# A change to a kernel

A Trainium2 kernel in raw Bass. Each change is traced through the code before it is run; then its result is given, and at the end why.

## The inputs

From the reference program:

~~~python
kernel_name = 'mk_cond_seq_d2_seqx_r8_a44a9b'
~~~

The reference program's inputs, by name, type and shape:

~~~text
x: float32 [16, 128, 128]
cond_1024: float32 [16, 128]
mask_BxS_bk1: bool [16, 128]
L0_cond_norm1_w: float32 [128]
L0_cond_film1_w: float32 [128, 256]
L0_cond_film1_b: float32 [256]
L0_cond_q_w: float32 [128, 128]
L0_cond_q_b: float32 [128]
L0_cond_k_w: float32 [128, 128]
L0_cond_k_b: float32 [128]
L0_cond_v_w: float32 [128, 128]
L0_cond_v_b: float32 [128]
L0_cond_proj_w: float32 [128, 128]
L0_cond_proj_b: float32 [128]
L0_cond_norm2_w: float32 [128]
L0_cond_film2_w: float32 [128, 256]
L0_cond_film2_b: float32 [256]
L0_cond_mlp_w1: float32 [128, 512]
L0_cond_mlp_b1: float32 [512]
L0_cond_mlp_w2: float32 [512, 128]
L0_cond_mlp_b2: float32 [128]
L1_cond_qkv_w: float32 [384, 128]
L1_cond_qkv_b: float32 [384]
L1_cond_proj_w: float32 [128, 128]
L1_cond_proj_b: float32 [128]
L1_cond_fc1_w: float32 [512, 128]
L1_cond_fc1_b: float32 [512]
L1_cond_fc2_w: float32 [128, 512]
L1_cond_fc2_b: float32 [128]
L1_cond_ada_w: float32 [768, 128]
L1_cond_ada_b: float32 [768]
~~~

## The kernel

This version passes the check below. Parts that the changes do not touch are left out, as marked.

~~~python
from contextlib import ExitStack
import concourse.bass as bass
from concourse import mybir
F32 = mybir.dt.float32
F32R = mybir.dt.float32r
BF16 = mybir.dt.bfloat16
I32 = mybir.dt.int32
ALU = mybir.AluOpType
ACT = mybir.ActivationFunctionType
AX = mybir.AxisListType
B, N, C = 16, 128, 128
H, HD = 16, 8
F = 4 * C
FC = F // C
# ... lines 15 to 23 stand in the diff
W_AT, _n = {}, 0
for _name, _size in _W:
    W_AT[_name] = _n
# ... lines 27 to 34 left out
def build(nc, x, weights, rows, mask, gates, out):
    with ExitStack() as ctx:
        def sb(name, shape, dt=F32):
            return ctx.enter_context(nc.sbuf_tensor(name, shape, dt))
        def sem(name):
            return ctx.enter_context(nc.semaphore(name))
        W = sb("W", [128, W_ALL])
        R = sb("R", [128, R_ALL])
        xs = sb("xs", [N, B, C])
        xb = sb("xb", [N, B, C])
        agg = sb("agg", [N, G, 2])
        mean = sb("mean", [N, 2, B])
        rstd = sb("rstd", [N, 4, B])
# ... lines 48 to 55 stand in the diff
        hT = [sb(f"hT{u}", [C, G, N]) for u in range(2)]
        scale = sb("scale", [C, 4, B])
        shift = sb("shift", [C, 4, B])
# ... lines 59 to 67 left out
        hid = [sb(f"hid{u}", [128, FC, G, N]) for u in range(2)]
# ... lines 69 to 84 left out
        xc = [sb(f"xc{u}", [N, C]) for u in range(4)]
        hc = [sb(f"hc{u}", [C, G, N]) for u in range(2)]
        q_sb, k_sb = pT0
        q_pad = sb("q_pad", [128, 4, B, N])
        k_pad = sb("k_pad", [128, 4, B, N])
        vx = [sb(f"vx{u}", [N, G, 8 * 64]) for u in range(2)]
        nm = [sb(f"nm{u}", [N, 16]) for u in range(2)]
        nmT = [sb(f"nmT{u}", [16, N]) for u in range(2)]
        pT = [shared[:, 4 * u:4 * u + 4] for u in range(2)]
        oT = [sb(f"oT{u}", [128, 2, N]) for u in range(2)]
        rden = [sb(f"rden{u}", [N, 16]) for u in range(2)]
        on = [sb(f"on{u}", [N, 16, HD]) for u in range(2)]
        onT = [sb(f"onT{u}", [C, N]) for u in range(2)]
        attn = [sb(f"attn{u}", [N, C]) for u in range(2)]
        gated = [sb(f"gated{u}", [N, C]) for u in range(2)]
        ps = ctx.enter_context(nc.psum_tensor("ps", [128, 8, 512], F32))
        def bank(i):
            return ps[:, i, :].rearrange("p (g n) -> p g n", g=G)
        def w(name, size=C, at=0):
            a = W_AT[name] + at
            return W[:, a:a + size]
# ... lines 106 to 108 left out
        def col(name, j):
            return w(name, 1, j)
        COL = {"q_b": 0, "k_b": 1, "v_b": 2, "n1": 3, "n2": 4, "film1": 5, "film2": 7, "mlp_b1": 9}
        COL1 = {"ada": 0, "v_b": 6, "fc1": 7, "q_b": 11, "k_b": 12}
        names = """x_in0 x_in1 x_in2 x_in3 w_film w_attn0 w_ada w_mlp0 w_block1 rows_in mask_in mask_rin gate_out gate_in y_out
            ident_ok half_ok spare_ok stats_ok film_mm film_one film_ok silu_e silu_one silu_ok
            ada_mm ada_ok gate_ok  wvp_mm wvp_ok bias_ok bcol_ok pbias_ok pad_zero aug_ok aug_out aug_in maskb_ok c_vinit
            a_pow a_xn a_xb a_T a_h a_Q a_K a_V a_qT a_kT a_v a_S a_max a_exp a_PT a_pT a_PV a_rden a_res
# ... lines 117 to 128 stand in the diff
        @block.sync
        def _(sp):
            sp.dma_start(xs[:, 0:G], x[:, 0:G]).then_inc(s["x_in0"], 16)
            for n, (a, b) in enumerate((("q", "x_end"), ("ada", "q1"), ("mlp1", "m_end"), ("q1", None))):
                a, b = W_AT[a], W_AT[b] if b else W_ALL
                sp.dma_start(W[:, a:b], weights[:, a:b]).then_inc(s[("w_attn0", "w_ada", "w_mlp0", "w_block1")[n]], 16)
# ... lines 135 to 141 left out
            for k, (to, at) in enumerate(((q_pad, MASK_ROW), (k_pad, MASK_ROW), (k_pad, MAX_ROW))):
                sp.dma_start(to[at:128:TILE].rearrange("r t b n -> r t (b n)"),
                             aug_rows[k].rearrange("b n -> (b n)").partition_broadcast(4).unsqueeze(1)
                             .broadcast_to((4, 4, B * N))).then_inc(s["aug_in"], 16)
            sp.wait_ge(s["gate_ok"], 1)
            sp.dma_start(gates, gate_rows[:].rearrange("b g c -> b (g c)")).then_inc(s["gate_out"], 16)
            sp.wait_ge(s["gate_out"], 16)
# ... lines 149 to 157 stand in the diff
            def spread_k(g):
                sp.wait_ge(s["c_k"], g + 1)
                spread(k_pad, k_sb, g, "c_ks")
            def shift(b):
                sp.wait_ge(s["c_nm"], b + 1)
                sp.dma_start(q_pad[MAX_ROW:128:TILE, :, b], nmT[b % 2][:]).then_inc(s["c_nms" + "01"[b % 2]], 16)
# ... lines 164 to 174 stand in the diff
            sp.wait_ge(s["y_out"], 5 * 16)
        @block.tensor
        def _(pe):
            mm = nc.tensor.matmul
            def transposes(dst, src, signal):
                for j in range(G):
                    ins = nc.tensor.transpose(dst[:, j], src[:, j], ident[:])
# ... lines 182 to 194 left out
            def a_scores(g):
# ... lines 196 to 198 left out
                for j in range(G):
                    ins = mm(bank(4 + 3 * u)[:, j], qT[u][:, j], kT[u][:, j], start=True, stop=True, skip_group_check=True)
# ... lines 201 to 205 left out
            def a_weighted(g):
# ... lines 207 to 209 left out
                for j in range(G):
                    ins = mm(bank(6)[:, j], pT0[g % 2][:, j], v0[g % 2][:, j], start=True, stop=True, skip_group_check=True)
                ins.then_inc(s["a_PV"], 1)
            def m_norm(p, g, t_bank):
                pe.wait_ge(s[p + "xn"], g + 1)
# ... lines 215 to 242 stand in the diff
            def project_k(g):
                mm(ps[:, K_BANK[g], :], w("k1"), hc[g % 2][:], start=True, stop=True).then_inc(s["c_K"], 1)
            def project_v(g):
                for j in range(G):
# ... lines 247 to 354 stand in the diff
                         start=(j == 0), stop=True, skip_group_check=True)
            ins.then_inc(s["film_mm"], 1)
# ... lines 357 to 359 left out
            mm(ps[:, 6, 0:C], w("vt"), w("proj"), start=True, stop=True).then_inc(s["wvp_mm"], 1)
# ... lines 361 to 367 left out
            for g in range(3):
# ... lines 369 to 376 left out
                if g == 2:
                    m_norm("b_", 0, 4)
# ... lines 379 to 385 stand in the diff
            pe.wait_ge(s["w_ada"], 16)
            pe.wait_ge(s["silu_ok"], 1)
            for n, j in enumerate((1, 4, 0, 3)):
                ins = mm(ps[:, 7, B * n:B * n + B], w("ada", C, C * j), silu[:], start=(n == 0), stop=True,
                         skip_group_check=True)
            for n, j in enumerate((2, 5)):
                mm(ps[0:B, 7, C * n + C:C * n + 2 * C], silu[:], w("ada", C, C * j), start=False, stop=True,
                   skip_group_check=True)
            pe.wait_ge(s["w_block1"], 16)
# ... lines 395 to 445 stand in the diff
            act.dma_start(W[:, 0:W_AT["q"]], weights[:, 0:W_AT["q"]]).then_inc(s["w_film"], 16)
            act.dma_start(R[:, :], rows.partition_broadcast(128)).then_inc(s["rows_in"], 16)
# ... lines 448 to 450 left out
            a(cond_e[:], w("cond", B), ACT.Exp, scale=-1.0).then_inc(s["silu_e"], 1)
            def affine(p, g, k, src):
                act.wait_ge(s[p + "T"], g + 1)
                for j in range(G):
                    b = G * g + j
                    ins = a(hT[g % 2][:, j], src[:, j], ACT.Identity, bias=shift[:, k, b:b + 1],
                            scale=scale[:, k, b:b + 1])
                ins.then_inc(s[p + "h"], 1)
# ... lines 459 to 476 left out
            for g in range(1, 4):
                a_kv(g)
                if g < 3:
                    affine("a_", g + 1, 0, bank(0))
# ... lines 481 to 507 stand in the diff
                v = ps[:, V_BANK[g], :].rearrange("n (a k d) -> n a k d", k=2, d=HD)
                slots = vx[g % 2][:].rearrange("n b (a z) -> n (b a) z", z=64)
# ... lines 510 to 584 stand in the diff
            v.memset(half[:], -0.5).then_inc(s["half_ok"], 1)
            v.memset(spare[:], 0.0).then_inc(s["spare_ok"], 1)
            v.memset(q_pad[:].rearrange("p t b n -> p (t b n)"), 0.0).then_inc(s["pad_zero"], 1)
            def statistics(k, g):
# ... lines 589 to 604 left out
                else:
                    v.tensor_copy(mean[:, 0, G * g:G * g + G], agg[:, :, 0]).then_inc(ok, 1)
                    v.tensor_scalar(ve, agg[:, :, 1], EPS, None, ALU.add).then_inc(ok, 1)
            def d_norm(g):
                dve.wait_ge(s["d_pow"], g + 1)
                if g > 1:
# ... lines 611 to 617 stand in the diff
            statistics(0, 0)
            dve.wait_ge(s["film_mm"], 1)
            for k, c in enumerate(("film1", "film2")):
                v.tensor_scalar(scale[:, k, :], ps[:, 7, 2 * B * k:2 * B * k + B], col("cols0", COL[c]), 1.0,
                                ALU.add, ALU.add).then_inc(s["film_one"], 1)
                v.tensor_scalar(shift[:, k, :], ps[:, 7, 2 * B * k + B:2 * B * k + 2 * B],
# ... lines 624 to 626 left out
                v.tensor_scalar(scale[:, k, :], scale[:, k, :], col("cols0", COL[n]), None, ALU.mult)\
# ... lines 628 to 637 left out
                v.tensor_scalar(qT[g % 2][:], bank(1), col("cols0", COL["q_b"]), C ** -0.5, ALU.add, ALU.mult)\
# ... lines 639 to 681 left out
            def b_residual(g):
                b = G * g
                dve.wait_ge(s["b_M2"], g + 1)
                dve.wait_ge(s["b_xb"], g + 1)
                v.tensor_tensor(xs[:, b:b + G], bank(5), xb[:, b:b + G], ALU.add).then_inc(s["b_res"], 1)
                dve.wait_ge(s["b_res"], g + 1)
            def d_residual(g, j, n):
# ... lines 689 to 695 stand in the diff
                v.tensor_tensor(xs[:, b:b + n], gmul[g % 2][:, rows], xb[:, b:b + n], ALU.add).then_inc(s["d_res"], 1)
            dve.wait_ge(s["ada_mm"], 1)
            for n, j in enumerate((1, 4, 0, 3)):
                dst = scale[:, 2 + n, :] if n < 2 else shift[:, n, :]
                ins = v.tensor_scalar(dst, ps[:, 7, B * n:B * n + B], col("cols1", COL1["ada"] + j),
                                      1.0 if n < 2 else 0.0, ALU.add, ALU.add)
            ins.then_inc(s["ada_ok"], 1)
            v.tensor_tensor(gate_rows[:].rearrange("b g c -> b (g c)"), ps[0:B, 7, C:3 * C], row("gate_b", 2 * C)[0:B, :],
                            ALU.add).then_inc(s["gate_ok"], 1)
            v.tensor_tensor(pbias1[:], ps[:, 7, 3 * C:4 * C], row("proj1_b"), ALU.add).then_inc(s["pbias_ok"], 1)
            b_residual(0)
            statistics(2, 0)
            def front_q(g):
# ... lines 709 to 728 stand in the diff
                v.tensor_tensor(on[b % 2][:], o[:, :, 0:HD], rden[b % 2][:].unsqueeze(2).broadcast_to((N, 16, HD)), ALU.mult)\
# ... lines 730 to 771 stand in the diff
            d_residual(3, 0, 2)
            d_residual(3, 2, 2)
        @block.gpsimd
        def _(pool):
# ... lines 776 to 778 left out
            p.affine_select(out=ident[:], in_=ident[:], compare_op=ALU.not_equal, fill=1.0, base=0,
                            pattern=[[-1, 128]], channel_multiplier=1).then_inc(s["ident_ok"], 1)
            p.memset(aug[:, 2, :], 1.0).then_inc(s["aug_ok"], 1)
            p.memset(k_pad[:].rearrange("p t b n -> p (t b n)"), 0.0).then_inc(s["pad_zero"], 1)
            def root(k, g, signal):
# ... lines 784 to 790 stand in the diff
            def bias_add(g, bias, signal):
                b = G * g
                p.tensor_tensor(xb[:, b:b + G], xs[:, b:b + G], bias.unsqueeze(1).broadcast_to((N, G, C)), ALU.add)\
                    .then_inc(signal, 1)
            def norm(k, g, p_):
# ... lines 796 to 801 left out
                for j in range(G):
                    b = G * g + j
                    ins = p.tensor_scalar(xn[g % 2][:, j], xs[:, b], rstd[:, k, b:b + 1], 0.0, ALU.mult, ALU.add)
# ... lines 805 to 808 left out
            p.tensor_scalar(bcol[:], ident[:], 0.0, col("cols0", COL["v_b"]), ALU.mult, ALU.add).then_inc(s["bcol_ok"], 1)
# ... lines 810 to 832 left out
            p.tensor_scalar(bcol1[:], ident[:], 0.0, col("cols1", COL1["v_b"]), ALU.mult, ALU.add).then_inc(s["bcol_ok"], 1)
# ... lines 834 to 845 left out
            def front_x(b):
                pool.wait_ge(s["c_pow"], b // G + 1)
                if b > 3:
                    pool.wait_ge(s["c_Tx"], b - 3)
                p.tensor_scalar(xc[b % 4][:], xs[:, b], mean[:, 0, b:b + 1], rstd[:, 2, b:b + 1], ALU.subtract, ALU.mult)\
                    .then_inc(s["c_xc"], 1)
            def prepare(b):
                p.tensor_tensor(gtmp[:, b % 2], gate[:, b, 0, :], pbias1[:], ALU.mult).then_inc(s["c_gp"], 1)
                pool.wait_ge(s["c_gp"], b + 1)
                p.tensor_tensor(xb[:, b], xs[:, b], gtmp[:, b % 2], ALU.add).then_inc(s["c_xb"], 1)
            def residual(b):
                pool.wait_ge(s["c_at"], b + 1)
                p.tensor_tensor(gated[b % 2][:], attn[b % 2][:], gate[:, b, 0, :], ALU.mult).then_inc(s["c_ga"], 1)
                pool.wait_ge(s["c_ga"], b + 1)
                pool.wait_ge(s["c_xb"], b + 1)
                p.tensor_tensor(xs[:, b], gated[b % 2][:], xb[:, b], ALU.add).then_inc(s["c_res"], 1)
            for b in range(LEAD + 1):
                if b % G == 0:
                    root(2, b // G, s["c_pow"])
# ... lines 865 to 882 stand in the diff
                p.tensor_tensor(gtmp[:], gate[:, b:b + G, 1, :], row("fc2_b").unsqueeze(1).broadcast_to((N, G, C)),
                                ALU.mult).then_inc(s["d_gp"], 1)
# ... lines 885 to 893 stand in the diff
    import concourse.bacc as bacc
    from concourse.bass_utils import run_bass_kernel_spmd
# ... lines 896 to 930 left out
~~~

## The check

Each version is built for the chip and then run in the instruction-level simulator with its race detector on. The run must end, and the outputs must be finite and agree with the reference within bounds. A version can fail by a data race, a semaphore race, a deadlock, NaN or inf, wrong values, a read of memory that it has not written, or a refusal by the build. The simulator fills memory that was never written with NaN and refuses most reads of bytes that still belong to an earlier tile.

## Change 1, to the kernel above

~~~diff
--- before.py
+++ after.py
@@ -15,9 +15,13 @@
 G = 4
 EPS = 1e-6
 MASKED = -1e9
-MASK_ROW, MAX_ROW = HD, HD + 1
-TILE = 32
+MASK_ROW, MAX_ROW = 1, 2
+TILE, STEP = 32, 4
 LEAD = 7
+S_BANK = (0, 1, 0, 4)
+T_BANK = (2, 5, 2, 3)
+UP_BANK = (0, 2, 3, 1, 4)
+DOWN_BANK = (5, 7)
 _W = [("cond", B), ("film1", 2 * C), ("film2", 2 * C), ("cols0", 16), ("q", C), ("k", C), ("vt", C),
       ("proj", C), ("x_end", 0), ("mlp1", F), ("mlp2", F), ("m_end", 0), ("ada", 6 * C),
       ("cols1", 16), ("q1", C), ("k1", C), ("v1", C), ("proj1", C), ("fc1", F), ("fc2", F)]
@@ -48,8 +52,8 @@
         var_eps = sb("var_eps", [N, 4, B])
         mean_sq = sb("mean_sq", [N, G])
         bn = sb("bn", [N, G, 6])
-        bn_c = sb("bn_c", [N, 6])
-        agg_c = sb("agg_c", [N, 2])
+        bn_c = sb("bn_c", [N, 2, 6])
+        stat = sb("stat", [N, B, 2])
         half = sb("half", [N, B])
         ident = sb("ident", [128, 128])
         xn = [sb(f"xn{u}", [N, G, C]) for u in range(2)]
@@ -117,12 +121,11 @@
             b_pow b_xn b_xb b_T b_h b_M1 b_gelu b_M2 b_res
             c_pow c_xb c_gp c_xc c_Tx c_h c_Q c_K c_V c_q c_k c_v c_qs c_ks
             c_S c_max c_NT c_nm c_nms0 c_nms1 c_T c_exp c_PV c_oT c_T2 c_rden c_on c_T3 c_onT c_pr c_at c_ga c_res c_st
-            d_pow d_xn d_xb d_T d_h d_M1 d_gelu d_M2 d_gm d_gp d_res""".split()
+            d_var d_pow d_xn d_xb d_T d_h d_M1 d_gelu d_M2 d_gm d_gp d_res""".split()
         s = {n: sem(n) for n in names}
         PER_GROUP = 2 * G + 2
         def stats_end(k, g):
             return PER_GROUP * (G * k + g + 1)
-        UP = (2, 3, 0, 1)
         K_BANK = (7, 6, 6, 6)
         V_BANK = (4, 6, 6, 6)
         block = ctx.enter_context(nc.Block())
@@ -149,9 +152,7 @@
             sp.wait_ge(s["maskb_ok"], 1)
             sp.dma_start(gate[:], gates.rearrange("b f -> (b f)").partition_broadcast(128)).then_inc(s["gate_in"], 16)
             def spread(to, of, g, signal):
-                for r in range(4):
-                    sp.dma_start(to[TILE * r:TILE * r + HD, :, G * g:G * g + G], of[TILE * r:TILE * r + TILE])\
-                        .then_inc(s[signal], 16)
+                sp.dma_start(to[0:128:STEP, :, G * g:G * g + G], of[:]).then_inc(s[signal], 16)
             def spread_q(g):
                 sp.wait_ge(s["c_q"], g + 1)
                 spread(q_pad, q_sb, g, "c_qs")
@@ -164,11 +165,11 @@
             spread_q(0)
             spread_k(0)
             for b in range(B):
+                if b % G == 0 and b // G + 1 < B // G:
+                    spread_q(b // G + 1)
+                if b % G == 1 and b // G + 1 < B // G:
+                    spread_k(b // G + 1)
                 shift(b)
-                if b + G < B and b % G == 0:
-                    spread_q(b // G + 1)
-                if b + G < B and b % G == 1:
-                    spread_k(b // G + 1)
             for n, (b, size) in enumerate(((0, G), (G, G), (2 * G, G), (3 * G, 2), (3 * G + 2, 2))):
                 sp.wait_ge(s["d_res"], n + 1)
                 sp.dma_start(out[:, b:b + size], xs[:, b:b + size]).then_inc(s["y_out"], 16)
@@ -215,28 +216,46 @@
                 if g:
                     pe.wait_ge(s[p + "h"], g)
                 transposes(bank(t_bank), xn[g % 2], s[p + "T"])
-            def m_up(p, g, w1, h_bank, chunks=range(FC), some=slice(None)):
-                for f in chunks[some]:
-                    if f == chunks[0]:
-                        pe.wait_ge(s[p + "h"], g + 1)
+            def b_up(g):
+                for f in range(FC):
+                    if f == 0:
+                        pe.wait_ge(s["b_h"], g + 1)
                     if g:
-                        pe.wait_ge(s[p + "gelu"], FC * (g - 1) + chunks.index(f) + 1)
-                    mm(ps[:, h_bank + f, :], w(w1, C, C * f), hT[g % 2][:], start=True, stop=True).then_inc(s[p + "M1"], 1)
-            def m_down(p, g, w2, o_bank, js=range(G)):
-                pe.wait_ge(s[p + "gelu"], FC * (g + 1))
-                if p == "b_" and g:
+                        pe.wait_ge(s["b_gelu"], FC * (g - 1) + f + 1)
+                    mm(ps[:, f, :], w("mlp1", C, C * f), hT[g % 2][:], start=True, stop=True).then_inc(s["b_M1"], 1)
+            def b_down(g):
+                pe.wait_ge(s["b_gelu"], FC * (g + 1))
+                if g:
                     pe.wait_ge(s["b_res"], g)
-                if p == "d_" and g > 1:
+                for j in range(G):
+                    for f in range(FC):
+                        ins = mm(bank(5)[:, j], hid[g % 2][:, f, j], w("mlp2", C, C * f),
+                                 start=(f == 0), stop=(f == FC - 1), skip_group_check=True)
+                ins.then_inc(s["b_M2"], 1)
+            def d_up(g, f):
+                n = FC * g + f
+                pe.wait_ge(s["d_h"], g + 1)
+                if n >= len(UP_BANK):
+                    pe.wait_ge(s["d_gelu"], n - len(UP_BANK) + 1)
+                mm(ps[:, UP_BANK[n % len(UP_BANK)], :], w("fc1", C, C * f), hT[g % 2][:], start=True, stop=True)\
+                    .then_inc(s["d_M1"], 1)
+            def d_down(g, o_bank, js=range(G)):
+                pe.wait_ge(s["d_gelu"], FC * (g + 1))
+                if g > 1:
                     pe.wait_ge(s["d_gm"], g - 1)
                 for j in js:
                     for f in range(FC):
-                        ins = mm(bank(o_bank)[:, j], hid[g % 2][:, f, j], w(w2, C, C * f),
+                        ins = mm(bank(o_bank)[:, j], hid[g % 2][:, f, j], w("fc2", C, C * f),
                                  start=(f == 0), stop=(f == FC - 1), skip_group_check=True)
-                    if j == G - 1 or (p == "d_" and j == G // 2 - 1):
-                        ins.then_inc(s[p + "M2"], 1)
+                    if j % 2:
+                        ins.then_inc(s["d_M2"], 1)
             def turn_x(b):
                 pe.wait_ge(s["c_xc"], b + 1)
-                nc.tensor.transpose(ps[:, 6, N * (b % G):N * (b % G) + N], xc[b % 4][:], ident[:]).then_inc(s["c_Tx"], 1)
+                if b < LEAD + 1:
+                    dst = ps[:, 6, N * (b % G):N * (b % G) + N]
+                else:
+                    dst = ps[:, 7, 2 * N:3 * N]
+                nc.tensor.transpose(dst, xc[b % 4][:], ident[:]).then_inc(s["c_Tx"], 1)
             def project_q(g):
                 pe.wait_ge(s["c_h"], G * (g + 1))
                 mm(ps[:, 6, :], w("q1"), hc[g % 2][:], start=True, stop=True).then_inc(s["c_Q"], 1)
@@ -247,108 +266,111 @@
                     ins = mm(bank(V_BANK[g])[:, j], hc[g % 2][:, j], w("v1"), start=True, stop=True,
                              skip_group_check=True)
                 ins.then_inc(s["c_V"], 1)
-            def scores(b):
-                if b % G == 0:
-                    pe.wait_ge(s["c_qs"], 64 * (b // G + 1))
-                    pe.wait_ge(s["c_ks"], 64 * (b // G + 1))
-                if b:
-                    pe.wait_ge(s["c_max"], 2 * b)
-                if b > 1:
-                    pe.wait_ge(s["c_exp"], 2 * (b - 2) + 1)
+            def score(b, r, t, to):
+                some = slice(TILE * r, TILE * r + TILE)
+                return mm(bank(to)[:, t], q_pad[some, t, b], k_pad[some, t, b], start=True, stop=True, skip_group_check=True)
+            def score_t(b, r, t, to):
+                some = slice(TILE * r, TILE * r + TILE)
+                return mm(bank(to)[:, t], k_pad[some, t, b], q_pad[some, t, b], start=True, stop=True, skip_group_check=True)
+            def whole_scores(b):
                 for t in range(4):
                     for r in range(4):
-                        some = slice(TILE * r, TILE * r + TILE)
-                        ins = mm(bank(r)[:, t], q_pad[some, t, b], k_pad[some, t, b], start=True, stop=True,
-                                 skip_group_check=True)
-                ins.then_inc(s["c_S"], 1)
-            def scores_t(b):
-                pe.wait_ge(s["c_nms" + "01"[b % 2]], 16 * (b // 2 + 1))
-                if b + 1 < B:
-                    pe.wait_ge(s["c_max"], 2 * (b + 1) + 1)
-                else:
-                    pe.wait_ge(s["c_exp"], 2 * (b - 1) + 1)
-                if b == 0:
-                    pe.wait_ge(s["b_res"], 4)
-                    pe.wait_ge(s["c_v"], 1)
-                else:
-                    pe.wait_ge(s["c_oT"], b)
+                        ins = score(b, r, t, r)
+                        if t == 3 and r % 2:
+                            ins.then_inc(s["c_S"], 1)
+            def whole_scores_t(b, banks):
                 for t in range(4):
                     for r in range(4):
-                        some = slice(TILE * r, TILE * r + TILE)
-                        ins = mm(bank((0, 1, 4, 5)[r])[:, t], k_pad[some, t, b], q_pad[some, t, b], start=True, stop=True,
-                                 skip_group_check=True)
-                ins.then_inc(s["c_T"], 1)
+                        ins = score_t(b, r, t, banks[r])
+                        if t == 3 and r > 1:
+                            ins.then_inc(s["c_T"], 1)
+            def slot(b, e):
+                r, q = 2 * e, 2 - 2 * e
+                for t in range(4):
+                    score(b, r, t, S_BANK[r])
+                    score_t(b - 2, q, t, T_BANK[q])
+                    one = score(b, r + 1, t, S_BANK[r + 1])
+                    two = score_t(b - 2, q + 1, t, T_BANK[q + 1])
+                one.then_inc(s["c_S"], 1)
+                two.then_inc(s["c_T"], 1)
+            def shifted(b):
+                pe.wait_ge(s["c_nms" + "01"[b % 2]], 16 * (b // 2 + 1))
+            def first_slot(b):
+                if b % G == 0:
+                    pe.wait_ge(s["c_qs"], 16 * (b // G + 1))
+                    pe.wait_ge(s["c_ks"], 16 * (b // G + 1))
+                shifted(b - 2)
+                pe.wait_ge(s["c_max"], 4 * (b - 1) + (4 if b == 2 else 3))
+                if b > 2:
+                    pe.wait_ge(s["c_exp"], 4 * (b - 3) + 3)
+                if b > 3:
+                    pe.wait_ge(s["c_oT"], 2 * (b - 3))
+                slot(b, 0)
+            def second_slot(b):
+                if b == 2:
+                    pe.wait_ge(s["c_v"], 1)
+                    pe.wait_ge(s["b_res"], 4)
+                pe.wait_ge(s["c_max"], 4 * b + 1)
+                pe.wait_ge(s["c_exp"], 4 * (b - 2) + 1)
+                slot(b, 1)
             def turn_maxima(b):
-                pe.wait_ge(s["c_max"], 2 * b + 2)
-                nc.tensor.transpose(ps[0:16, 7, 3 * N:4 * N], nm[b % 2][:], ident[:]).then_inc(s["c_NT"], 1)
-            def weighted(b):
-                pe.wait_ge(s["c_exp"], 2 * b + 2)
-                pe.wait_ge(s["c_v"], b // G + 1)
+                pe.wait_ge(s["c_max"], 4 * b + 4)
+                nc.tensor.transpose(ps[0:16, 6, 3 * N:4 * N], nm[b % 2][:], ident[:]).then_inc(s["c_NT"], 1)
+            def weighted(b, e, to, at=0):
                 v = vx[b // G % 2][:, b % G].rearrange("n (e j s c) -> n e j s c", e=2, j=4, s=2)
                 p = pT[b % 2].rearrange("n (e s) j q -> n e j s q", e=2)
-                for e in range(2):
-                    for s2 in range(2):
-                        for j in range(4):
-                            ins = mm(ps[32 * j:32 * j + 32, 5, N * e:N * e + N], v[:, e, j, s2], p[:, e, j, s2],
-                                     start=(s2 == 0), stop=(s2 == 1), skip_group_check=True)
+                for s2 in range(2):
+                    for j in range(4):
+                        ins = mm(ps[32 * j:32 * j + 32, to, at:at + N], v[:, e, j, s2], p[:, e, j, s2],
+                                 start=(s2 == 0), stop=(s2 == 1), skip_group_check=True)
                 ins.then_inc(s["c_PV"], 1)
             def back_a(b):
-                pe.wait_ge(s["c_oT"], b + 1)
+                pe.wait_ge(s["c_oT"], 2 * b + 2)
                 if b:
-                    pe.wait_ge(s["c_at"], b - 1 if b < B - 2 else b)
-                    pe.wait_ge(s["c_onT"], b)
+                    pe.wait_ge(s["c_on"], b)
                 for e in range(2):
-                    ins = nc.tensor.transpose(ps[:, 7, 128 * e:128 * e + 128], oT[b % 2][:, e], ident[:])
+                    ins = nc.tensor.transpose(ps[:, 6, 128 * e:128 * e + 128], oT[b % 2][:, e], ident[:])
                 ins.then_inc(s["c_T2"], 1)
             def back_b(b):
                 pe.wait_ge(s["c_on"], b + 1)
-                nc.tensor.transpose(ps[:, 7, 2 * N:3 * N], on[b % 2][:].rearrange("n h d -> n (h d)"), ident[:]).then_inc(s["c_T3"], 1)
+                if b:
+                    pe.wait_ge(s["c_at"], b)
+                nc.tensor.transpose(ps[:, 7, N:2 * N], on[b % 2][:].rearrange("n h d -> n (h d)"), ident[:]).then_inc(s["c_T3"], 1)
             def back_c(b):
                 pe.wait_ge(s["c_onT"], b + 1)
-                pe.wait_ge(s["c_nm"], min(b + 4, B))
-                mm(ps[:, 7, 3 * N:3 * N + C], onT[b % 2][:], w("proj1"), start=True, stop=True).then_inc(s["c_pr"], 1)
-            def step(b):
-                if b < B:
-                    scores(b)
-                if b >= B:
-                    back_b(b - 3)
-                    if b == B:
-                        back_c(B - 4)
-                if 0 <= b - 2 < B:
-                    weighted(b - 2)
-                if 0 <= b - 3 < B - 3:
-                    back_b(b - 3)
-                if b and b + LEAD < B:
-                    if b % G == 1:
-                        pe.wait_ge(s["c_q"], b // G + 2)
-                    elif b % G == 2:
-                        pe.wait_ge(s["c_k"], b // G + 2)
-                    elif b % G == 3:
-                        pe.wait_ge(s["c_v"], b // G + 2)
+                mm(ps[:, 7, 0:C], onT[b % 2][:], w("proj1"), start=True, stop=True).then_inc(s["c_pr"], 1)
+            def between(b):
+                g = b - 1
+                if g % G < 3 and g // G + 1 < B // G:
+                    pe.wait_ge(s[("c_q", "c_k", "c_v")[g % G]], g // G + 2)
+                if b in (13, 15):
+                    pe.wait_ge(s["d_h"], (b - 11) // 2)
+                if b >= 4:
+                    back_a(b - 4)
+                turn_maxima(b - 1)
+                if b + LEAD < B:
+                    pe.wait_ge(s["c_h"], b + LEAD)
                     turn_x(b + LEAD)
-                if 0 <= b - 4 < B - 4:
-                    back_c(b - 4)
-                if b >= B:
-                    back_c(b - 3)
-                if b == B:
-                    m_up("d_", 0, "fc1", 0, UP, slice(0, 2))
-                if 0 <= b - 1 < B:
-                    scores_t(b - 1)
-                if 0 <= b - 2 < B:
-                    back_a(b - 2)
-                if b < B:
-                    turn_maxima(b)
-                if b % G < 3 and b // G + 1 < B // G:
-                    g = b // G + 1
-                    pe.wait_ge(s["c_h"], min(b + LEAD + 1, B))
-                    if b % G == 0:
-                        project_q(g)
-                    elif b % G == 1:
-                        pe.wait_ge(s["c_q"], g + 1)
-                        project_k(g)
-                    else:
-                        pe.wait_ge(s["c_k"], g + 1)
-                        project_v(g)
+                if b >= 5:
+                    back_c(b - 5)
+            def behind(b):
+                pe.wait_ge(s["c_max"], 4 * b + 2)
+                pe.wait_ge(s["c_exp"], 4 * (b - 2) + 2)
+                if b >= 3:
+                    pe.wait_ge(s["c_v"], (b - 3) // G + 1)
+                    weighted(b - 3, 0, 1)
+                    weighted(b - 3, 1, 3)
+                if b + LEAD < B:
+                    pe.wait_ge(s["c_h"], b + LEAD + 1)
+                if b >= 4:
+                    back_b(b - 4)
+                project(b)
+            def project(b):
+                g = b // G + 1
+                if g < B // G and b % G < 3:
+                    if b:
+                        pe.wait_ge(s["c_nm"], b)
+                    (project_q, project_k, project_v)[b % G](g)
             pe.wait_ge(s["w_film"], 16)
             for j in range(4):
                 ins = mm(ps[:, 7, B * j:B * j + B], w(("film1", "film2")[j // 2], C, C * (j % 2)), w("cond", B),
@@ -379,7 +401,7 @@
                 a_scores(g + 1)
                 a_weighted(g)
             pe.wait_ge(s["w_mlp0"], 16)
-            m_up("b_", 0, "mlp1", 0)
+            b_up(0)
             a_turn(3)
             m_norm("b_", 1, 4)
             a_weighted(3)
@@ -395,51 +417,105 @@
             pe.wait_ge(s["bcol_ok"], 2)
             mm(ps[:, 7, 3 * C:4 * C], bcol1[:], w("proj1"), start=False, stop=True, skip_group_check=True)\
                 .then_inc(s["ada_mm"], 1)
-            m_down("b_", 0, "mlp2", 5)
-            m_up("b_", 1, "mlp1", 0)
+            b_down(0)
+            b_up(1)
             m_norm("b_", 2, 4)
-            m_up("b_", 2, "mlp1", 0)
+            b_up(2)
             m_norm("b_", 3, 4)
             pe.wait_ge(s["a_res"], B)
             for b in range(G):
                 turn_x(b)
-            m_down("b_", 1, "mlp2", 5)
+            b_down(1)
             project_q(0)
             pe.wait_ge(s["pbias_ok"], 1)
             project_k(0)
-            m_up("b_", 3, "mlp1", 0)
+            b_up(3)
             project_v(0)
-            m_down("b_", 2, "mlp2", 5)
+            b_down(2)
             pe.wait_ge(s["c_q"], 1)
             for b in range(G, 2 * G):
                 turn_x(b)
-            m_down("b_", 3, "mlp2", 5)
-            pe.wait_ge(s["c_vinit"], 4)
             pe.wait_ge(s["aug_in"], 3 * 16)
             pe.wait_ge(s["b_gelu"], FC * 4)
-            for b in range(B):
-                step(b)
+            pe.wait_ge(s["c_qs"], 16)
+            pe.wait_ge(s["c_ks"], 16)
+            whole_scores(0)
+            b_down(3)
+            pe.wait_ge(s["c_vinit"], 4)
+            pe.wait_ge(s["c_k"], 1)
+            pe.wait_ge(s["c_h"], 2 * G)
+            turn_maxima(0)
+            whole_scores(1)
+            pe.wait_ge(s["c_nm"], 1)
+            project_q(1)
+            turn_x(LEAD + 1)
+            pe.wait_ge(s["c_q"], 2)
+            project(1)
+            for b in range(2, B):
+                first_slot(b)
+                between(b)
+                second_slot(b)
+                behind(b)
+                if b in (12, 14):
+                    pe.wait_ge(s["c_nm"], b)
+                    pe.wait_ge(s["c_on"], b - 3)
+                    m_norm("d_", (b - 12) // 2, 6)
+            shifted(B - 2)
+            pe.wait_ge(s["c_max"], 4 * B)
+            pe.wait_ge(s["c_exp"], 4 * (B - 2))
+            pe.wait_ge(s["c_oT"], 2 * (B - 3))
+            whole_scores_t(B - 2, (0, 5, 2, 3))
+            back_a(B - 4)
+            turn_maxima(B - 1)
+            back_c(B - 5)
             pe.wait_ge(s["c_v"], B // G)
-            m_norm("d_", 0, 6)
-            pe.wait_ge(s["c_max"], 2 * B)
-            step(B)
-            m_norm("d_", 1, 6)
-            pe.wait_ge(s["c_exp"], 2 * B - 1)
-            m_up("d_", 0, "fc1", 0, UP, slice(2, 4))
-            step(B + 1)
-            m_up("d_", 1, "fc1", 0, UP, slice(0, 2))
-            step(B + 2)
-            m_up("d_", 1, "fc1", 0, UP, slice(2, 4))
+            weighted(B - 3, 0, 1)
+            weighted(B - 3, 1, 4)
+            back_b(B - 4)
+            pe.wait_ge(s["c_exp"], 4 * (B - 2) + 3)
+            d_up(0, 0)
+            shifted(B - 1)
+            pe.wait_ge(s["c_oT"], 2 * (B - 2))
+            whole_scores_t(B - 1, (1, 4, 2, 3))
+            back_a(B - 3)
+            back_c(B - 4)
+            pe.wait_ge(s["c_exp"], 4 * (B - 1))
+            weighted(B - 2, 0, 5)
+            weighted(B - 2, 1, 5, N)
+            back_b(B - 3)
+            pe.wait_ge(s["c_exp"], 4 * (B - 1) + 1)
+            d_up(0, 1)
+            pe.wait_ge(s["c_exp"], 4 * (B - 1) + 2)
+            d_up(0, 2)
+            pe.wait_ge(s["c_exp"], 4 * B)
+            pe.wait_ge(s["c_oT"], 2 * (B - 1))
+            weighted(B - 1, 0, 5)
+            weighted(B - 1, 1, 5, N)
+            d_up(0, 3)
+            back_a(B - 2)
+            back_c(B - 3)
+            back_b(B - 2)
+            d_up(1, 0)
+            back_a(B - 1)
+            back_c(B - 2)
+            d_up(1, 1)
+            back_b(B - 1)
+            d_up(1, 2)
+            d_up(1, 3)
+            back_c(B - 1)
+            d_down(0, 5)
             m_norm("d_", 2, 6)
+            for f in range(FC):
+                d_up(2, f)
+            m_norm("d_", 3, 6)
             pe.wait_ge(s["c_at"], B)
-            m_down("d_", 0, "fc2", 7)
-            m_up("d_", 2, "fc1", 0, UP)
-            m_norm("d_", 3, 6)
-            m_down("d_", 1, "fc2", 5)
-            m_up("d_", 3, "fc1", 0, UP)
-            m_down("d_", 2, "fc2", 7)
-            m_down("d_", 3, "fc2", 5, range(2))
-            m_down("d_", 3, "fc2", 6, range(2, 4))
+            d_down(1, 7)
+            for f in range(FC):
+                d_up(3, f)
+            d_down(2, 5)
+            d_down(3, 7, range(2))
+            pe.wait_ge(s["d_h"], 4)
+            d_down(3, 6, range(2, 4))
         @block.scalar
         def _(act):
             a = nc.scalar.activation
@@ -481,27 +557,28 @@
                 else:
                     affine("b_", 0, 1, bank(4))
                 a_exp(g)
-            def gelus(p, g, func, bcols, bat, h_bank, chunks=range(FC), some=slice(None)):
-                for f in chunks[some]:
-                    act.wait_ge(s[p + "M1"], FC * g + chunks.index(f) + 1)
+            def b_gelus(g):
+                for f in range(FC):
+                    act.wait_ge(s["b_M1"], FC * g + f + 1)
                     if g > 1:
-                        act.wait_ge(s[p + "M2"], (g - 1) * (2 if p == "d_" else 1))
-                    a(hid[g % 2][:, f], bank(h_bank + f), func, bias=col(bcols, bat + f)).then_inc(s[p + "gelu"], 1)
-            gelus("b_", 0, ACT.Gelu, "cols0", COL["mlp_b1"], 0)
+                        act.wait_ge(s["b_M2"], g - 1)
+                    a(hid[g % 2][:, f], bank(f), ACT.Gelu, bias=col("cols0", COL["mlp_b1"] + f)).then_inc(s["b_gelu"], 1)
+            b_gelus(0)
             affine("b_", 1, 1, bank(4))
-            gelus("b_", 1, ACT.Gelu, "cols0", COL["mlp_b1"], 0)
+            b_gelus(1)
             affine("b_", 2, 1, bank(4))
-            gelus("b_", 2, ACT.Gelu, "cols0", COL["mlp_b1"], 0)
+            b_gelus(2)
             affine("b_", 3, 1, bank(4))
             def front_h(b):
                 act.wait_ge(s["c_Tx"], {0: G, G: LEAD + 1}.get(b, b + 1))
                 act.wait_ge(s["ada_ok"], 1)
-                a(hc[b // G % 2][:, b % G], bank(6)[:, b % G], ACT.Identity, bias=shift[:, 2, b:b + 1],
+                src = ps[:, 6, N * (b % G):N * (b % G) + N] if b < LEAD + 1 else ps[:, 7, 2 * N:3 * N]
+                a(hc[b // G % 2][:, b % G], src, ACT.Identity, bias=shift[:, 2, b:b + 1],
                   scale=scale[:, 2, b:b + 1]).then_inc(s["c_h"], 1)
             def front_k(g):
                 act.wait_ge(s["c_K"], g + 1)
                 if g:
-                    act.wait_ge(s["c_ks"], 64 * g)
+                    act.wait_ge(s["c_ks"], 16 * g)
                 a(k_sb[:], bank(K_BANK[g]), ACT.Identity, bias=col("cols1", COL1["k_b"])).then_inc(s["c_k"], 1)
             def front_v(g):
                 act.wait_ge(s["c_V"], g + 1)
@@ -510,75 +587,96 @@
                 for k in range(2):
                     ins = a(slots[:, :, 48 * k:48 * k + HD], v[:, :, k], ACT.Copy)
                 ins.then_inc(s["c_v"], 1)
-            def weights_of(b, e):
-                act.wait_ge(s["c_T"], b + 1)
-                a(pT[b % 2][:, 2 * e:2 * e + 2], ps[:, 4 * e:4 * e + 2, :].rearrange("n r (t q) -> n r t q", t=4),
-                  ACT.Exp, scale=HD ** -0.5).then_inc(s["c_exp"], 1)
+            def weights_of(b, r, of):
+                act.wait_ge(s["c_T"], 2 * b + (1 if b < B - 2 and r > 1 or r == 2 else 2))
+                a(pT[b % 2][:, r], bank(of), ACT.Exp, scale=HD ** -0.5).then_inc(s["c_exp"], 1)
             def turned_o(b):
                 act.wait_ge(s["c_T3"], b + 1)
                 if b:
                     act.wait_ge(s["c_pr"], b)
-                a(onT[b % 2][:], ps[:, 7, 2 * N:3 * N], ACT.Copy).then_inc(s["c_onT"], 1)
-            def back_o(b):
-                act.wait_ge(s["c_PV"], b + 1)
-                a(oT[b % 2][:], ps[:, 5, 0:2 * N].rearrange("p (e n) -> p e n", e=2), ACT.Copy).then_inc(s["c_oT"], 1)
+                a(onT[b % 2][:], ps[:, 7, N:2 * N], ACT.Copy).then_inc(s["c_onT"], 1)
+            def back_o(b, e, of, at=0):
+                act.wait_ge(s["c_PV"], 2 * b + (e + 1 if b < B - 2 else 2))
+                a(oT[b % 2][:, e], ps[:, of, at:at + N], ACT.Copy).then_inc(s["c_oT"], 1)
             def projected(b):
                 act.wait_ge(s["c_pr"], b + 1)
                 if b > 1:
                     act.wait_ge(s["c_ga"], b - 1)
-                a(attn[b % 2][:], ps[:, 7, 3 * N:3 * N + C], ACT.Copy).then_inc(s["c_at"], 1)
+                a(attn[b % 2][:], ps[:, 7, 0:C], ACT.Copy).then_inc(s["c_at"], 1)
             def step(b):
-                if 0 <= b - 2 < B - 1:
-                    weights_of(b - 2, 1)
-                if b % G == 2 and b // G + 1 < B // G:
+                if b >= 2:
+                    weights_of(b - 2, 2, T_BANK[2])
+                    weights_of(b - 2, 3, T_BANK[3])
+                if b >= 5:
+                    projected(b - 5)
+                if 0 < b and b + LEAD < B:
+                    front_h(b + LEAD)
+                if b >= 2:
+                    weights_of(b - 2, 0, T_BANK[0])
+                    weights_of(b - 2, 1, T_BANK[1])
+                if b >= 3:
+                    back_o(b - 3, 0, 1)
+                    back_o(b - 3, 1, 3)
+                if b >= 4:
+                    turned_o(b - 4)
+                if b % G == 1 and b // G + 1 < B // G:
                     front_k(b // G + 1)
-                elif b % G == 3 and b // G + 1 < B // G:
+                elif b % G == 2 and b // G + 1 < B // G:
                     front_v(b // G + 1)
-                if b == B:
-                    projected(B - 4)
-                if b >= B:
-                    turned_o(b - 3)
-                if 0 <= b - 2 < B:
-                    back_o(b - 2)
-                if 0 <= b - 3 < B - 3:
-                    turned_o(b - 3)
-                if 0 <= b - 4 < B - 4:
-                    projected(b - 4)
-                if b and b + LEAD < B:
-                    front_h(b + LEAD)
-                if b >= B:
-                    projected(b - 3)
-                if 0 <= b - 1 < B:
-                    weights_of(b - 1, 0)
-            gelu = ACT.Gelu_apprx_tanh
-            def d_gelus(g, some=slice(None)):
-                gelus("d_", g, gelu, "cols1", COL1["fc1"], 0, UP, some)
+            def d_gelu(g, f):
+                n = FC * g + f
+                act.wait_ge(s["d_M1"], n + 1)
+                if g > 1:
+                    act.wait_ge(s["d_M2"], (g - 1) * 2)
+                a(hid[g % 2][:, f], bank(UP_BANK[n % len(UP_BANK)]), ACT.Gelu_apprx_tanh, bias=col("cols1", COL1["fc1"] + f))\
+                    .then_inc(s["d_gelu"], 1)
             for b in range(G):
                 front_h(b)
             front_k(0)
-            gelus("b_", 3, ACT.Gelu, "cols0", COL["mlp_b1"], 0)
+            b_gelus(3)
             act.wait_ge(s["c_vinit"], 2)
             front_v(0)
             for b in range(G, 2 * G):
                 front_h(b)
             act.wait_ge(s["spare_ok"], 1)
             a(spare[:], spare[:], ACT.Exp)
-            for b in range(B):
+            for b in range(1, B):
                 step(b)
-            affine("d_", 0, 3, bank(6))
-            step(B)
-            weights_of(B - 1, 1)
-            affine("d_", 1, 3, bank(6))
-            d_gelus(0, slice(0, 1))
-            step(B + 1)
-            d_gelus(0, slice(1, 2))
-            step(B + 2)
-            d_gelus(0, slice(2, 4))
-            d_gelus(1)
-            affine("d_", 2, 3, bank(6))
-            d_gelus(2)
-            affine("d_", 3, 3, bank(6))
-            d_gelus(3)
+                if b in (12, 14):
+                    affine("d_", (b - 12) // 2, 3, bank(6))
+            weights_of(B - 2, 2, 2)
+            weights_of(B - 2, 3, 3)
+            weights_of(B - 2, 0, 0)
+            weights_of(B - 2, 1, 5)
+            projected(B - 5)
+            back_o(B - 3, 0, 1)
+            back_o(B - 3, 1, 4)
+            turned_o(B - 4)
+            weights_of(B - 1, 2, 2)
+            weights_of(B - 1, 3, 3)
+            weights_of(B - 1, 0, 1)
+            weights_of(B - 1, 1, 4)
+            projected(B - 4)
+            back_o(B - 2, 0, 5)
+            back_o(B - 2, 1, 5, N)
+            turned_o(B - 3)
+            d_gelu(0, 0)
+            back_o(B - 1, 0, 5)
+            back_o(B - 1, 1, 5, N)
+            projected(B - 3)
+            d_gelu(0, 1)
+            turned_o(B - 2)
+            d_gelu(0, 2)
+            projected(B - 2)
+            d_gelu(0, 3)
+            turned_o(B - 1)
+            projected(B - 1)
+            for f in range(FC):
+                d_gelu(1, f)
+            for g in (2, 3):
+                affine("d_", g, 3, bank(6))
+                for f in range(FC):
+                    d_gelu(g, f)
         @block.vector
         def _(dve):
             v = nc.vector
@@ -611,7 +709,7 @@
                     dve.wait_ge(s["d_T"], g - 1)
                 for j in range(G):
                     b = G * g + j
-                    ins = v.tensor_scalar(xn[g % 2][:, j], xs[:, b], mean[:, 1, b:b + 1], rstd[:, 3, b:b + 1],
+                    ins = v.tensor_scalar(xn[g % 2][:, j], xs[:, b], stat[:, b, 0:1], rstd[:, 3, b:b + 1],
                                           ALU.subtract, ALU.mult)
                 ins.then_inc(s["d_xn"], 1)
             dve.wait_ge(s["x_in0"], 16)
@@ -689,7 +787,7 @@
                 b = G * g + j
                 dve.wait_ge(s["d_M2"], 2 * g + (j + n) // 2)
                 rows = slice(j, j + n)
-                o = bank(6 if n < G and j else (7, 5)[g % 2])[:, rows]
+                o = bank(6 if n < G and j else DOWN_BANK[g % 2])[:, rows]
                 v.tensor_tensor(gmul[g % 2][:, rows], o, gate[:, b:b + n, 1, :], ALU.mult).then_inc(s["d_gm"], 1)
                 dve.wait_ge(s["d_gm"], g + 1 + j // 2)
                 dve.wait_ge(s["d_xb"], g + 1)
@@ -709,20 +807,17 @@
                 dve.wait_ge(s["c_Q"], g + 1)
                 dve.wait_ge(s["maskb_ok"], 1)
                 if g:
-                    dve.wait_ge(s["c_qs"], 64 * g)
+                    dve.wait_ge(s["c_qs"], 16 * g)
                 v.scalar_tensor_tensor(out=q_sb[:], in0=bank(6), scalar=col("cols1", COL1["q_b"]),
                                        in1=mask_b[:, G * g:G * g + G], op0=ALU.add, op1=ALU.mult).then_inc(s["c_q"], 1)
-            def maxima(b):
-                dve.wait_ge(s["c_S"], b + 1)
-                for e in range(2):
-                    v.tensor_reduce(nm[b % 2][:, 8 * e:8 * e + 8],
-                                    ps[:, 2 * e:2 * e + 2, :].rearrange("n r (t k) -> n (r t) k", t=4), AX.X, ALU.max,
-                                    negate=True).then_inc(s["c_max"], 1)
+            def maximum(b, r, of):
+                dve.wait_ge(s["c_S"], 2 * b + 1 + r // 2)
+                v.tensor_reduce(nm[b % 2][:, 4 * r:4 * r + 4], bank(of), AX.X, ALU.max, negate=True).then_inc(s["c_max"], 1)
             def turned_max(b):
                 dve.wait_ge(s["c_NT"], b + 1)
-                v.tensor_copy(nmT[b % 2][:], ps[0:16, 7, 3 * N:4 * N]).then_inc(s["c_nm"], 1)
+                v.tensor_copy(nmT[b % 2][:], ps[0:16, 6, 3 * N:4 * N]).then_inc(s["c_nm"], 1)
             def normalise(b):
-                o = ps[:, 7, 0:256].rearrange("n (h z) -> n h z", z=16)
+                o = ps[:, 6, 0:256].rearrange("n (h z) -> n h z", z=16)
                 dve.wait_ge(s["c_T2"], b + 1)
                 v.reciprocal(rden[b % 2][:], o[:, :, HD]).then_inc(s["c_rden"], 1)
                 dve.wait_ge(s["c_rden"], b + 1)
@@ -730,42 +825,49 @@
                     .then_inc(s["c_on"], 1)
             def next_statistics(b):
                 dve.wait_ge(s["c_res"], b + 1)
-                v.bn_stats(bn_c[:], xs[:, b]).then_inc(s["c_st"], 1)
-                dve.wait_ge(s["c_st"], 4 * b + 1)
-                v.bn_aggr(agg_c[:], bn_c[:]).then_inc(s["c_st"], 1)
-                dve.wait_ge(s["c_st"], 4 * b + 2)
-                v.tensor_scalar(var_eps[:, 3, b:b + 1], agg_c[:, 1:2], EPS, None, ALU.add).then_inc(s["c_st"], 1)
-                v.tensor_copy(mean[:, 1, b:b + 1], agg_c[:, 0:1]).then_inc(s["c_st"], 1)
+                v.bn_stats(bn_c[:, b % 2], xs[:, b]).then_inc(s["c_st"], 1)
+                dve.wait_ge(s["c_st"], 2 * b + 1)
+                v.bn_aggr(stat[:, b], bn_c[:, b % 2]).then_inc(s["c_st"], 1)
             def step(b):
-                if b < B:
-                    maxima(b)
-                    turned_max(b)
-                if 0 <= b - 2 < B:
-                    normalise(b - 2)
+                maximum(b, 0, S_BANK[0])
+                turned_max(b - 1)
+                maximum(b, 1, S_BANK[1])
+                if b >= 4:
+                    normalise(b - 4)
+                maximum(b, 2, S_BANK[2])
+                maximum(b, 3, S_BANK[3])
                 if b % G == 0 and b // G + 1 < B // G:
                     front_q(b // G + 1)
-                if 0 <= b - 5 < B and b < B:
+                if b >= 5:
                     next_statistics(b - 5)
-                if b >= B:
-                    if b == B:
-                        next_statistics(B - 5)
-                    next_statistics(b - 4)
             b_residual(1)
             front_q(0)
             statistics(2, 1)
             b_residual(2)
             statistics(2, 2)
+            for r in range(4):
+                maximum(0, r, r)
+            turned_max(0)
             b_residual(3)
+            for r in range(4):
+                maximum(1, r, r)
+            front_q(1)
             statistics(2, 3)
-            for b in range(B - 1):
+            for b in range(2, B):
                 step(b)
-            d_norm(0)
-            step(B - 1)
-            d_norm(1)
-            for b in range(B, B + 4):
-                step(b)
-                if b == B + 1:
-                    d_norm(2)
+                if b in (11, 13):
+                    d_norm((b - 11) // 2)
+            turned_max(B - 1)
+            normalise(B - 4)
+            next_statistics(B - 5)
+            normalise(B - 3)
+            next_statistics(B - 4)
+            d_norm(2)
+            normalise(B - 2)
+            next_statistics(B - 3)
+            normalise(B - 1)
+            next_statistics(B - 2)
+            next_statistics(B - 1)
             d_norm(3)
             for g in range(3):
                 d_residual(g, 0, G)
@@ -784,7 +886,10 @@
                 if k < 3:
                     pool.wait_ge(s["stats_ok"], stats_end(k, g))
                 else:
-                    pool.wait_ge(s["c_st"], 4 * G * (g + 1))
+                    pool.wait_ge(s["c_st"], 2 * G * (g + 1))
+                    p.tensor_scalar(var_eps[:, k, G * g:G * g + G], stat[:, G * g:G * g + G, 1], 1.0, EPS, ALU.mult, ALU.add)\
+                        .then_inc(s["d_var"], 1)
+                    pool.wait_ge(s["d_var"], g + 1)
                 pool.wait_ge(s["half_ok"], 1)
                 p.tensor_tensor(rstd[:, k, G * g:G * g + G], var_eps[:, k, G * g:G * g + G], half[:, 0:G], ALU.pow)\
                     .then_inc(signal, 1)
@@ -865,18 +970,6 @@
                 front_x(b)
             pool.wait_ge(s["gate_in"], 16)
             pool.wait_ge(s["pbias_ok"], 1)
-            for b in range(B + 3):
-                if b + LEAD + 1 < B:
-                    if (b + LEAD + 1) % G == 0:
-                        root(2, (b + LEAD + 1) // G, s["c_pow"])
-                    front_x(b + LEAD + 1)
-                if b < B:
-                    prepare(b)
-                for k in (b - 4,) if b < B else (B - 4, B - 3) if b == B else (b - 3,):
-                    if k >= 0:
-                        residual(k)
-                        if k % G == 0 and k:
-                            root(3, k // G - 1, s["d_pow"])
             def d_bias(g):
                 b = G * g
                 pool.wait_ge(s["c_res"], b + G)
@@ -885,9 +978,29 @@
                 pool.wait_ge(s["d_gp"], g + 1)
                 p.tensor_tensor(xb[:, b:b + G], xs[:, b:b + G], gtmp[:], ALU.add).then_inc(s["d_xb"], 1)
                 pool.wait_ge(s["d_xb"], g + 1)
-            d_bias(0)
+            for b in range(B):
+                if b + LEAD + 1 < B:
+                    if (b + LEAD + 1) % G == 0:
+                        root(2, (b + LEAD + 1) // G, s["c_pow"])
+                    front_x(b + LEAD + 1)
+                prepare(b)
+                if b >= 5:
+                    residual(b - 5)
+                if b in (9, 13):
+                    root(3, (b - 9) // G, s["d_pow"])
+                if b == 11:
+                    pool.wait_ge(s["c_xb"], b + 1)
+                    d_bias(0)
+            pool.wait_ge(s["c_xb"], B)
+            residual(B - 5)
+            d_bias(1)
+            residual(B - 4)
+            root(3, 2, s["d_pow"])
+            residual(B - 3)
+            residual(B - 2)
+            residual(B - 1)
             root(3, 3, s["d_pow"])
-            for g in range(1, 4):
+            for g in (2, 3):
                 d_bias(g)
 def kernel(**inputs):
     import numpy as np
~~~

### Trace

1. Hunks in order.
 - Constants: MASK_ROW/MAX_ROW become 1/2; STEP, S_BANK, T_BANK, UP_BANK, DOWN_BANK are new.
 - `bn_c` is doubled; `stat` replaces `agg_c`; `d_var` is added.
 - SP: `spread` is one DMA (16, not 64) and runs before `shift`.
 - PE: MLP helpers split into b_/d_; `turn_x` uses bank 7 from b=8; scores run in slots; back end uses banks 6 and 7; tail is new.
 - ACT: exp per bank, new step order, new tail.
 - DVE: `maximum` per r, statistics into `stat`, new order.
 - Pool: root(3) forms var_eps; d_bias(0) moves into the loop.

2. `to[0:128:STEP, :, ...]` is 32 partitions x 4 x 4 x 128, equal in count to `of[:]`, if that is 128 x 4 x 128. Source partition 32r+4d+t goes to partition 32r+4d, tile t, where the old form gave 32r+d. Do the extra rows collide? Rows 1 and 2 of each 32 are not multiples of 4, and `pad_zero` clears the rest. q and k move alike, so the dot product holds.

3. Slots. slot(b,0) writes score rows 0,1 to banks 0,1 and transposed rows 2,3 to banks 2,3. slot(b,1) writes rows 2,3 to banks 0,4 and rows 0,1 to banks 2,5. Inside a slot the four row tiles have four banks. Bank 0 is reused after `c_max, 4*b+1`, bank 2 after `c_exp, 4*(b-2)+1`. Banks 1 and 3 pass to `weighted` after 4b+2 and 4(b-2)+2, and return after `c_oT, 2*(b-3)`. At b=2: c_max 8, then c_v 1 and b_res 4 free banks 4 and 5.

4. Counts. c_S rises twice per b and `maximum` waits 2b+1+r//2. c_T rises once per slot; exps run r=2,3,0,1, waiting 1,1,2,2. For b=14,15 r=2 waits 1 and the others 2, matching increments on r=2 and r=3. The Trainium skill states that MATMULs complete in program order, so one increment covers those before it.

5. Start-up deadlock? whole_scores(0) needs c_qs and c_ks 16; DVE reaches maximum(0) before b_residual(3), and PE reaches b_down(3) after those scores. front_q(1) needs project_q(1), which waits c_nm 1 and c_h 8; ACT has front_h(4..7) ahead of step(1). project(1) gives c_K 2 for front_k(1), SP then spreads k and issues shift(1), first needed by first_slot(3). No cycle.

6. Semaphore reuse. spread_q(2) starts after c_q 3, which needs project_q(2) in behind(4), after first_slot(4) consumed c_qs 32. shift(2) needs turn_maxima(2) in between(3), after shifted(0). Neither wait can be met by a later increment.

7. Buffers. front_v(2) overwrites vx[0] after c_V 3, issued in behind(6) after weighted(3). front_h(8) overwrites hc[0] after turn_x(8), behind project_v(0). nmT[b%2] is rewritten only after turn_maxima(b), which follows shifted(b-1). `stat` is written by bn_aggr before `c_st, 2*G*(g+1)`; d_norm reads it after d_pow. gtmp and xb in d_bias(0) are separated by c_xb 12 and d_xb.

8. Bank 6: back_a writes 0:256, turn_maxima 384:512. Could normalise(b-4) read while turn_maxima(b-1) writes? DVE first does turned_max(b-1), which waits that transpose. back_b waits c_on b-3 before project writes the bank; c_q, c_k or c_v precedes the next back_a. m_norm waits c_nm and c_on, and between(13) and between(15) wait d_h. Every reader here is fenced, across columns too.

9. Bank 7 on PE: between(b) issues turn_x(b+7) at 256:384, then back_c(b-5) at 0:128; behind(b) issues back_b(b-4) at 128:256. Readers are all ACT: projected, front_h, turned_o. back_c against front_h: projected(b-5) stands ahead of front_h(b+7) on ACT and waits c_pr, so front_h follows back_c. back_b waits c_h b+8 and c_at b-4.

10. That leaves turn_x against turned_o. Is the read of back_b(0) over before turn_x(12)? behind(4) issues back_b(0); ACT step(4) ends `back_o(1,...)`, then `turned_o(0)`. PE's later waits: project(4) takes c_nm 4, c_h 12; first_slot(5) takes shifted(3), c_max 19, c_exp 11, c_oT 4; between(5) takes c_q 3, c_oT 4, c_on 1, c_max 20, c_h 12, c_xc 13. c_exp 11, c_h 12 and c_oT 4 are all signalled before turned_o(0) on ACT. c_onT 1 is awaited only by back_c(0), after turn_x.

11. Could another engine carry that order? c_q 3 comes from front_q(2), waiting c_Q and c_qs; normalise(0) waits c_T2 and c_rden; shift(3) waits c_nm 4. Pool's front_x(12) waits c_pow and c_Tx 9 and precedes residual(0), the first c_at wait. None follows turned_o(0). So the PE write of bank 7 columns 256:384 and the ACT read of columns 128:256 on the same partitions are unordered.

12. Other trips: between(6) waits c_k 3 and between(7) c_v 3, both signalled after that step's turned_o, so they close. between(8) has g=7, no such wait; front_h(14) and back_o(4) precede turned_o(3), so turn_x(15) is exposed again. The Trainium skill says two engines on one bank and quadrant collide even at disjoint columns, and bids guarding by bank. The c_oT wait before slot(5,0) makes actual overlap in time unlikely, but it is not an order.

13. Tail. d_up(0,0) uses bank 0 after c_exp 59; d_up(0,1..3) use banks 2,3,1 after 61, 62, 64. weighted(14) takes bank 5 after 60, weighted(15) after c_oT 30. ACT's projected(13) needs back_c(13), which waits only c_onT 14, already given. d_up(1,1) has n=5 and needs d_gelu 1. d_norm(2) needs root(3,2), after residual(12) and c_at 13. No cycle appears.

14. Weighing: layout, counts and the printed waits of slots and tail hold. The one gap is bank 7 at turn_x(12) against turned_o(0), recurring at turn_x(15). The columns differ, so it counts only if order is demanded per bank, as the skill demands. The forecast is a data race of the PSUM bank kind, with a pass possible if only overlapping bytes or overlapping times are judged.

Verdict before the run: it fails with a data race (chance of passing: 42 in 100).

### Result

The version failed with a data race.

~~~text
PsumBankConflict: PSUM bank conflict (core 0): PE WRITE(ps) and the earlier Activation READ(ps) both use PSUM bank 7, partitions 0-31, and nothing orders them: the earlier instruction is Activation instruction #114 and engine PE is only synchronized with Activation instructions through #113.
Prior Instruction I-1948 : ACT Activation wait:S[c_T3]>=1 out=[dt.float32@onT0_set:[[128, 128], [1, 128]]] in=[dt.float32@ps_set+3712:[[4096, 128], [1, 128]], 0, 1, 0] func=ActivationFunctionType.Copy  update:S[c_onT]++1
Current Instruction I-697 :  PE Matmult wait:S[c_xc]>=13 out=[dt.float32@ps_set+3840:[[4096, 128], [1, 128]]] in=[dt.float32@ident_set:[[128, 128], [1, 128]], dt.float32@xc0_set:[[128, 128], [1, 128]]] start_tensor_calc=True stop_tensor_calc=True is_transpose=True tile_size=(128, 128) tile_position=(0, 0)  update:S[c_Tx]++1
~~~

## Trying a fix

Step 10 found it: PE's transpose into bank 7 (`c_xc` 13, `turn_x(12)`) is unordered after Activation #114, the `c_T3` 1 read in `turned_o(0)`. A repair must put `c_onT` before `turn_x`; moving `back_c` up would expose `projected`. The guard also covers `turn_x(15)`.

~~~diff
--- before.py
+++ after.py
@@ -351,4 +351,6 @@
                 if b + LEAD < B:
                     pe.wait_ge(s["c_h"], b + LEAD)
+                    if b >= 5:
+                        pe.wait_ge(s["c_onT"], b - 4)
                     turn_x(b + LEAD)
                 if b >= 5:
~~~

At `between(b)` the count `b - 4` includes `turned_o(b - 5)`, so its bank 7 read ends before `turn_x`. Its inputs, `back_b(b - 5)` and `back_c(b - 6)`, were issued earlier, so no cycle forms, and the next increment needs a later `back_b`. The printed bank 6 and tail orders also close when recounted. A second fault hidden in the long reordering, or in omitted lines, remains the main risk, but a pass is likelier. Chance of passing: 77 in 100.

The patched version passed the check.

The pass confirms that `pe.wait_ge(s["c_onT"], b - 4)` cures the race; the patched version was not run on a chip. It gives up `turn_x(12)` and `turn_x(15)` running ahead of the reads. At `between(6)` and `between(7)` `c_k` 3 and `c_v` 3 already gave that order. "A repair must put `c_onT` before `turn_x`" is too strong: writing `turn_x` to another bank whose reads are ordered against it would also do. No other printed place needs mending.

## Why change 1 failed

The deciding rule is in the message and in the Trainium skill's PSUM page: two engines on one bank and quadrant need ordering, even at disjoint columns. Before the change `turn_x` wrote only bank 6, while `turned_o` read bank 7, so the pair shared no bank. On a chip, it says, overlap raises `PSUM_COLLISION`, and the colliding read mostly gets wrong data. Whether these two would overlap after the `slot(5, 0)` matmuls is not run.

The trace in hindsight. The forecast was right. Steps 10 and 11 decided it, and both hold: they name the exact pair, and no DVE or Pool path follows the read. Step 12's second exposure, `turn_x(15)` against `turned_o(3)`, also recounts; the patched version removes it, since `between(8)` then waits for `c_onT` 4. The result settles step 14's doubt: of two engines on one PSUM bank and quadrant this checker demands order, even at disjoint columns. Step 2 rested on the left-out shape of `pT0`. Step 12's "unlikely" overlap in time is a guess that no run tests.

To carry over. When a transpose or matmul output moves into a PSUM bank shared by other columns, check that every read or write of that bank by another engine, on the same quadrants, is ordered before or after the PE write, by a wait or a chain of waits. A wait that only reaches the instruction just before the access on that engine does not order it.
